# A change to a kernel

A Trainium2 kernel in Tile for eight cores. Each change is traced through the code before it is run; then its result is given, and at the end why.

## The inputs

From the reference program:

~~~python
kernel_name = 'mk_seq_preln_d2_jaxref_r8_2c1e12'
~~~

The reference program's inputs, by name, type and shape, before any split over the cores:

~~~text
L0_attn_x: bfloat16 [8, 1024, 128]
L0_attn_q_w: bfloat16 [128, 128]
L0_attn_k_w: bfloat16 [128, 128]
L0_attn_v_w: bfloat16 [128, 128]
L0_attn_o_w: bfloat16 [128, 128]
L0_attn_cs_w1: bfloat16 [32, 128]
L0_attn_cs_b1: bfloat16 [32]
L0_attn_cs_w2: bfloat16 [16, 32]
L0_attn_cs_b2: bfloat16 [16]
L0_attn_decay_params: bfloat16 [16, 8]
L0_ffn_Wg: bfloat16 [8, 128]
L0_ffn_W1: bfloat16 [8, 352, 128]
L0_ffn_W2: bfloat16 [8, 128, 352]
L0_ffn_W3: bfloat16 [8, 352, 128]
L1_attn_Win: bfloat16 [128, 128]
L1_attn_b_in: bfloat16 [128]
L1_attn_Wg: bfloat16 [128, 128]
L1_attn_bg: bfloat16 [128]
L1_attn_Wout: bfloat16 [128, 128]
L1_attn_bout: bfloat16 [128]
L1_attn_convw: bfloat16 [128, 3]
L1_attn_convb: bfloat16 [128]
L1_attn_A: bfloat16 [128, 16]
L1_attn_Wb: bfloat16 [128, 16]
L1_attn_bb: bfloat16 [16]
L1_attn_Wc: bfloat16 [128, 16]
L1_attn_bc: bfloat16 [16]
L1_attn_Wdt: bfloat16 [128, 128]
L1_attn_bdt: bfloat16 [128]
L1_ffn_gate_w: bfloat16 [8, 128]
L1_ffn_gate_bias: bfloat16 [8]
L1_ffn_w1: bfloat16 [8, 128, 128]
L1_ffn_w3: bfloat16 [8, 128, 128]
L1_ffn_w2: bfloat16 [8, 128, 128]
L1_ffn_sw1: bfloat16 [256, 128]
L1_ffn_sw3: bfloat16 [256, 128]
L1_ffn_sw2: bfloat16 [128, 256]
~~~

## The kernel

This version passes the check below.

~~~python
import numpy as np
from concourse import mybir
BF = mybir.dt.bfloat16
F32 = mybir.dt.float32
I32 = mybir.dt.int32
OP = mybir.AluOpType
AF = mybir.ActivationFunctionType
AX = mybir.AxisListType
P = 128
T = 1024
NE = 8
HID = 352
HOFF = (0, 128, 224)
EPS = 1e-5
def input_shard_spec():
    return {"L0_attn_x": (("core_a", "core_b", "hbm"), None, None)}
def kernel(tc, ins, outs):
    from contextlib import ExitStack
    with ExitStack() as es:
        _Kernel(tc, ins, outs, es).run()
class _Kernel:
    def __init__(self, tc, ins, outs, es):
        self.tc, self.nc, self.ins, self.out = tc, tc.nc, ins, outs[0]
        self.es = es
        ent = es.enter_context
        self.cp = ent(tc.sbuf_pool(name="consts", bufs=1))
        self.wp = ent(tc.sbuf_pool(name="work", bufs=2))
        self.pp = ent(tc.psum_pool(name="pp", bufs=2))
        self.dp = ent(tc.tile_pool(name="dram", bufs=2, space=mybir_space_dram()))
    def ct(self, shape, dt, name):
        return self.cp.tile(list(shape), dt, name=name)
    def _ps(self, tag, bufs):
        return self.pp.tile([P, 512], F32, name=tag, tag=tag, bufs=bufs)
    def A(self):
        return self._ps("ha", 2)
    def B(self):
        return self._ps("hb", 2)
    def C(self):
        return self._ps("hc", 1)
    def LC(self):
        return self._ps("lc", 1)
    def X(self, which="px"):
        return self._ps(which, 1)
    def mm(self, out, lhsT, rhs, start=True, stop=True):
        return self.nc.tensor.matmul(out, lhsT, rhs, start=start, stop=stop)
    def load(self):
        nc, ins = self.nc, self.ins
        ident = np.eye(P, dtype=np.float32)
        cent = ident - 1.0 / P
        ones = np.full((P, P), 1.0 / P, dtype=np.float32)
        import ml_dtypes
        cst = nc.inline_tensor(np.concatenate([ident, cent, ones], 1).astype(ml_dtypes.bfloat16), name="cst")
        tieb = nc.inline_tensor(np.tile(np.arange(7, -1, -1, dtype=np.int32), (P, 4)), name="tieb")
        x = ins["L0_attn_x"][:, :, :].rearrange("b t d -> (b t) d")
        self.xT = self.ct([P, T], BF, "xT")
        self.cst = self.ct([P, 3 * P], BF, "cstt")
        self.I = self.cst[:, 0:P]
        self.CM = self.cst[:, P : 2 * P]
        self.ONE = self.cst[:, 2 * P : 2 * P + 1]
        nat = {}
        self.nat = nat
        q = nc.sync
        def natload(key, shape):
            t = self.ct(shape, BF, "n_" + key)
            q.dma_start(out=t[:], in_=ins[key][:, :])
            nat[key] = t
        def vec(key, n=P):
            return ins[key][:].rearrange("(p o) -> p o", o=1)
        self.cola = self.ct([P, 4], BF, "cola")
        self.colb = self.ct([P, 32], BF, "colb")
        nc.vector.memset(self.cola[:], 0.0)
        nc.vector.memset(self.colb[:], 0.0)
        q.dma_start_transpose(out=self.xT[:, 0:512], in_=x[0:512, :])
        q.dma_start(out=self.cst[:], in_=cst[:, :])
        natload("L0_attn_k_w", [P, P])
        natload("L0_attn_q_w", [P, P])
        natload("L0_attn_cs_w1", [32, P])
        natload("L0_attn_cs_w2", [16, 32])
        q.dma_start(out=self.cola[:, 0:1], in_=ins["L0_attn_decay_params"][:, :].rearrange("h (e o) -> (h e) o", o=1))
        q.dma_start(out=self.cola[0:32, 1:2], in_=vec("L0_attn_cs_b1"))
        self.b2t = self.ct([16, 1], BF, "b2t")
        q.dma_start(out=self.b2t[:], in_=vec("L0_attn_cs_b2"))
        natload("L0_attn_v_w", [P, P])
        natload("L0_attn_o_w", [P, P])
        natload("L0_ffn_Wg", [8, P])
        natload("L1_ffn_gate_w", [8, P])
        self.tieb = self.ct([P, 32], I32, "tieb")
        q.dma_start(out=self.tieb[:], in_=tieb[:, :])
        q.dma_start_transpose(out=self.xT[:, 512:1024], in_=x[512:1024, :])
        def tload(key, shape, src, name=None):
            t = self.ct(shape, BF, "t_" + (name or key))
            q.dma_start_transpose(out=t[:], in_=src)
            return t
        self.W1 = tload("L0_ffn_W1", [P, NE * HID], ins["L0_ffn_W1"][:, :, :].rearrange("e h d -> (e h) d"))
        self.W3 = tload("L0_ffn_W3", [P, NE * HID], ins["L0_ffn_W3"][:, :, :].rearrange("e h d -> (e h) d"))
        w2 = ins["L0_ffn_W2"][:, :, :].rearrange("e d h -> (e d) h")
        self.W2 = self.ct([P, 3, NE * P], BF, "W2")
        q.dma_start_transpose(out=self.W2[:, 0:2, :], in_=w2[:, 0:256])
        q.dma_start_transpose(out=self.W2[:, 2, :], in_=w2[:, 224:352])
        cb = self.colb
        for c, key in ((2, "L1_attn_b_in"), (3, "L1_attn_bg"), (4, "L1_attn_bout"), (5, "L1_attn_convb"), (6, "L1_attn_bdt")):
            q.dma_start(out=cb[:, c : c + 1], in_=vec(key))
        q.dma_start(out=cb[:, 7:10], in_=ins["L1_attn_convw"][:, :])
        q.dma_start(out=cb[:, 10:26], in_=ins["L1_attn_A"][:, :])
        q.dma_start(out=cb[0:16, 26:27], in_=vec("L1_attn_bb"))
        q.dma_start(out=cb[16:32, 26:27], in_=vec("L1_attn_bc"))
        for k in ("Win", "Wg", "Wout", "Wdt"):
            natload("L1_attn_" + k, [P, P])
        self.wbc = self.ct([P, 32], BF, "wbc")
        q.dma_start(out=self.wbc[:, 0:16], in_=ins["L1_attn_Wb"][:, :])
        q.dma_start(out=self.wbc[:, 16:32], in_=ins["L1_attn_Wc"][:, :])
        gb = ins["L1_ffn_gate_bias"][:].rearrange("(a e) -> a e", a=1)
        self.gbb = self.ct([P, 8], BF, "gbb")
        q.dma_start(out=self.gbb[:], in_=gb.to_broadcast([P, 8]))
        flat = lambda k: ins[k][:, :, :].rearrange("e a b -> (e a) b")
        self.V1 = self.ct([P, NE + 2, P], BF, "V1")
        self.V3 = self.ct([P, NE + 2, P], BF, "V3")
        self.V2 = self.ct([P, NE + 2, P], BF, "V2")
        f2 = lambda ap: ap.rearrange("p e d -> p (e d)")
        q.dma_start_transpose(out=f2(self.V1[:, 0:8, :]), in_=flat("L1_ffn_w1"))
        q.dma_start_transpose(out=f2(self.V3[:, 0:8, :]), in_=flat("L1_ffn_w3"))
        q.dma_start_transpose(out=f2(self.V2[:, 0:8, :]), in_=flat("L1_ffn_w2"))
        q.dma_start_transpose(out=f2(self.V1[:, 8:10, :]), in_=ins["L1_ffn_sw1"][:, :])
        q.dma_start_transpose(out=f2(self.V3[:, 8:10, :]), in_=ins["L1_ffn_sw3"][:, :])
        q.dma_start_transpose(out=self.V2[:, 8:10, :], in_=ins["L1_ffn_sw2"][:, :])
    def prep1(self):
        nc, nat = self.nc, self.nat
        act = nc.scalar.activation
        warm = self.ct([P, 1], F32, "warm")
        nc.vector.memset(warm[:], 0.0)
        act(out=warm[:], in_=warm[:], func=AF.Silu)
        self.mhalf = self.ct([P, 8], F32, "mhalf")
        nc.vector.memset(self.mhalf[:], -0.5)
        self.ca = self.ct([P, 4], F32, "ca")
        nc.vector.tensor_copy(self.ca[:], self.cola[:])
        I = self.I
        ps = self.B()
        for i, k in enumerate(("q", "k")):
            self.mm(ps[:, i * P : (i + 1) * P], nat[f"L0_attn_{k}_w"][:], I)
        self.mm(ps[:, 256:288], nat["L0_attn_cs_w1"][:], I[0:32, 0:32])
        self.mm(ps[:, 288:296], nat["L0_ffn_Wg"][:], I[0:8, 0:8])
        self.mm(ps[:, 296:304], nat["L1_ffn_gate_w"][:], I[0:8, 0:8])
        self.qk = self.ct([P, 304], BF, "qk")
        nc.vector.tensor_copy(self.qk[:], ps[:, 0:304])
        self.qT, self.kT, self.csT = self.qk[:, 0:P], self.qk[:, P : 2 * P], self.qk[:, 256:288]
        self.WgT, self.gwT = self.qk[:, 288:296], self.qk[:, 296:304]
        E16 = I[0:16, 0:16].rearrange("k (h o) -> k h o", o=1).to_broadcast([16, 16, 8])
        e16 = self.ct([16, P], BF, "e16")
        nc.vector.tensor_copy(e16[:].rearrange("k (h e) -> k h e", e=8), E16)
        ps = self.B()
        self.mm(ps[0:32, 0:128], nat["L0_attn_cs_w2"][:], e16[:])
        self.mm(ps[:, 128:129], e16[:], self.b2t[:])
        self.cs2 = self.ct([32, P], BF, "cs2")
        nc.vector.tensor_copy(self.cs2[:], ps[0:32, 0:128])
        self.hb2 = self.ct([P, 1], F32, "hb2")
        nc.vector.tensor_scalar(out=self.hb2[:], in0=ps[:, 128:129], scalar1=0.5, scalar2=None, op0=OP.mult)
        self.base = self.ct([P, 3], F32, "base")
        act(out=self.base[:, 0:1], in_=self.ca[:, 0:1], func=AF.Tanh, scale=0.5)
        nc.vector.tensor_scalar(out=self.base[:, 1:2], in0=self.base[:, 0:1], scalar1=0.05, scalar2=0.05, op0=OP.mult, op1=OP.add)
        nc.vector.tensor_scalar(out=self.base[:, 2:3], in0=self.base[:, 0:1], scalar1=0.55, scalar2=0.55, op0=OP.mult, op1=OP.add)
        Rrep = I.rearrange("k (h f o) -> k f h o", f=8, o=1).to_broadcast([P, 8, 16, 8])
        self.vrepw = self.ct([P, 8, P], BF, "vrepw")
        for g in range(2):
            pv = self.A()
            self.mm(pv[:].rearrange("p (f h e) -> p f h e", f=4, e=8), nat["L0_attn_v_w"][:], Rrep[:, 4 * g : 4 * g + 4])
            nc.scalar.copy(out=self.vrepw[:, 4 * g : 4 * g + 4, :].rearrange("p f m -> p (f m)"), in_=pv[:])
        self.owr = self.ct([P, 8, 16, 8], BF, "owr")
        ow = nat["L0_attn_o_w"][:].rearrange("d (h f o) -> d f h o", f=8, o=1).to_broadcast([P, 8, 16, 8])
        nc.vector.tensor_copy(self.owr[:], ow)
        self.orepw = self.ct([P, 8, P], BF, "orepw")
        for g in range(2):
            pv = self.A()
            for f in range(4):
                self.mm(pv[:, f * P : (f + 1) * P], self.owr[:, 4 * g + f].rearrange("d h e -> d (h e)"), I)
            nc.scalar.copy(out=self.orepw[:, 4 * g : 4 * g + 4, :].rearrange("p f m -> p (f m)"), in_=pv[:])
    def prep2(self):
        self.x1 = self.ct([P, T], BF, "x1")
        self.x2 = self.ct([P, T], BF, "x2")
        self.xp = self.ct([P, T + 2], BF, "xp")
        self.z = self.ct([P, T], BF, "z")
        self.gst = self.ct([P, 8], F32, "gst")
        self.hst = self.ct([P, 16], F32, "hst")
    def prep3(self):
        nc, I = self.nc, self.I
        nc.vector.memset(self.W2[0:32, 2, :], 0.0)
    def prep4(self):
        nc, I = self.nc, self.I
        self.cf = self.ct([P, 32], F32, "cf")
        nc.gpsimd.tensor_copy(self.cf[:], self.colb[:])
        self.convd = self.ct([P, 3, P], BF, "convd")
        for k in range(3):
            nc.gpsimd.tensor_scalar(out=self.convd[:, k, :], in0=I, scalar1=self.cf[:, 7 + k : 8 + k], scalar2=None, op0=OP.mult)
        self.gbf = self.ct([P, 2, 8], F32, "gbf")
        nc.gpsimd.tensor_copy(self.gbf[:], self.gbb[:].rearrange("p (o e) -> p o e", o=1).to_broadcast([P, 2, 8]))
        nc.gpsimd.memset(self.xp[:, 0:1], 0.0)
        nc.gpsimd.memset(self.xp[:, T + 1 : T + 2], 0.0)
    def ln(self, x, n, tag, px="px", bufs=2):
        nc, wp = self.nc, self.wp
        J = n // P
        W = 512 if tag == "1" else 256
        pc = self.X(px)
        self.mm(pc[:, 0:n], self.CM, x)
        xc = wp.tile([P, W], BF, name="xc" + tag)
        sq = wp.tile([P, W], BF, name="sq" + tag)
        nc.scalar.copy(out=xc[:, 0:n], in_=pc[:, 0:n])
        nc.scalar.activation(out=sq[:, 0:n], in_=pc[:, 0:n], func=AF.Square)
        pv = self.X(px)
        for j in range(J):
            self.mm(pv[:, j : j + 1], sq[:, j * P : (j + 1) * P], self.ONE)
        v = wp.tile([P, 4], F32, name="lnv" + tag)
        nc.vector.tensor_scalar(out=v[:, 0:J], in0=pv[:, 0:J], scalar1=EPS, scalar2=None, op0=OP.add)
        r = wp.tile([P, 4], BF, name="lnr" + tag)
        nc.gpsimd.tensor_tensor(out=r[:, 0:J], in0=v[:, 0:J], in1=self.mhalf[:, 0:J], op=OP.pow)
        pr = self.X(px)
        for j in range(J):
            self.mm(pr[:, j * P : (j + 1) * P], r[:, j : j + 1].to_broadcast([P, P]), self.I)
        xn = wp.tile([P, W], BF, name="xn" + tag, tag="xn" + tag, bufs=bufs)
        nc.vector.tensor_tensor(out=xn[:, 0:n], in0=xc[:, 0:n], in1=pr[:, 0:n], op=OP.mult)
        return xn
    def pre1(self, c):
        nc, wp = self.nc, self.wp
        act = nc.scalar.activation
        n, t0 = 512, 512 * c
        xn = self.ln(self.xT[:, t0 : t0 + n], n, "1")
        pl = self.X()
        self.mm(pl[0:32, 0:n], self.csT, xn[:])
        pk = self.X("py")
        self.mm(pk[:, 0:n], self.kT, xn[:])
        u = wp.tile([32, n], BF, name="u1")
        act(out=u[:], in_=pl[0:32, 0:n], func=AF.Tanh, bias=self.ca[0:32, 1:2])
        k = wp.tile([P, n], BF, name="k1")
        nc.scalar.copy(out=k[:], in_=pk[:, 0:n])
        pl = self.X()
        self.mm(pl[:, 0:n], self.cs2[:], u[:])
        lam = wp.tile([P, n], F32, name="lam")
        act(out=lam[:], in_=pl[:, 0:n], func=AF.Tanh, scale=0.5, bias=self.hb2[:])
        pq = self.X("py")
        self.mm(pq[:, 0:n], self.qT, xn[:])
        q = wp.tile([P, n], BF, name="q1")
        nc.scalar.copy(out=q[:], in_=pq[:, 0:n])
        nc.vector.tensor_scalar(out=lam[:], in0=lam[:], scalar1=self.base[:, 1:2], scalar2=self.base[:, 2:3], op0=OP.mult, op1=OP.add)
        nc.vector.tensor_scalar(out=lam[:], in0=lam[:], scalar1=0.0, scalar2=0.9995, op0=OP.max, op1=OP.min)
        return [[t[:, 256 * h : 256 * h + 256] for t in (xn, k, q, lam)] for h in range(2)]
    def s1(self, c, xn, k, q, lam):
        nc, wp = self.nc, self.wp
        n, t0 = 256, 256 * c
        po = self.LC()
        b2 = lambda ap: ap.rearrange("p (o t) -> p o t", o=1).to_broadcast([P, 2, n])
        for g in range(4):
            pv = self.A()
            for i in range(2):
                self.mm(pv[:, i * n : (i + 1) * n], self.vrepw[:, 2 * g + i, :], xn)
            vr = wp.tile([P, 2, n], BF, name="vr", bufs=3)
            nc.scalar.copy(out=vr[:].rearrange("p f t -> p (f t)"), in_=pv[:])
            nc.gpsimd.tensor_tensor(out=vr[:], in0=vr[:], in1=b2(k), op=OP.mult)
            S = wp.tile([P, 2, n], BF, name="S", bufs=3)
            for i in range(2):
                f = 2 * g + i
                nc.vector.tensor_tensor_scan(S[:, i, :], lam, vr[:, i, :], 0.0 if c == 0 else self.gst[:, f : f + 1], OP.mult, OP.add)
            if c < 3:
                nc.vector.tensor_copy(self.gst[:, 2 * g : 2 * g + 2], S[:, :, n - 1])
            pr = wp.tile([P, 2, n], BF, name="qS", bufs=2)
            nc.vector.tensor_tensor(out=pr[:], in0=S[:], in1=b2(q), op=OP.mult)
            for i in range(2):
                f = 2 * g + i
                self.mm(po[:, 0:n], self.orepw[:, f, :], pr[:, i, :], start=f == 0, stop=f == 7)
        nc.vector.tensor_tensor(out=self.x1[:, t0 : t0 + n], in0=po[:, 0:n], in1=self.xT[:, t0 : t0 + n], op=OP.add)
    def route(self, xn, n, wT, bias, tag, px="py"):
        nc, wp = self.nc, self.wp
        J = n // P
        sh = [P, J, 8]
        def t(nm, dt=F32):
            return wp.tile([P, 2, 8], dt, name=nm)
        b8 = lambda ap: ap.rearrange("p (j o) -> p j o", o=1).to_broadcast(sh)
        pl = self.X(px)
        for j in range(J):
            self.mm(pl[:, j * 8 : j * 8 + 8], xn[:, j * P : (j + 1) * P], wT)
        plv = pl[:, 0 : J * 8].rearrange("p (j e) -> p j e", e=8)
        m = wp.tile([P, 2], F32, name="rm")
        nc.vector.tensor_reduce(out=m[:, 0:J], in_=plv, axis=AX.X, op=OP.max)
        d = t("rd")
        nc.vector.tensor_tensor(out=d[:, 0:J], in0=plv, in1=b8(m[:, 0:J]), op=OP.subtract)
        th = t("rth")
        nc.scalar.activation(out=th[:, 0:J], in_=d[:, 0:J], func=AF.Tanh, scale=0.5)
        den = t("rden")
        nc.vector.tensor_scalar(out=den[:, 0:J], in0=th[:, 0:J], scalar1=-1.0, scalar2=1.0, op0=OP.mult, op1=OP.add)
        nc.vector.reciprocal(out=den[:, 0:J], in_=den[:, 0:J])
        ex = t("rex")
        nc.vector.scalar_tensor_tensor(out=ex[:, 0:J], in0=th[:, 0:J], scalar=1.0, in1=den[:, 0:J], op0=OP.add, op1=OP.mult)
        Z = wp.tile([P, 2], F32, name="rZ")
        nc.vector.tensor_reduce(out=Z[:, 0:J], in_=ex[:, 0:J], axis=AX.X, op=OP.add)
        rz = wp.tile([P, 2], F32, name="rrz")
        if bias is not None:
            nc.vector.reciprocal(out=rz[:, 0:J], in_=Z[:, 0:J])
            nc.vector.tensor_tensor(out=ex[:, 0:J], in0=ex[:, 0:J], in1=b8(rz[:, 0:J]), op=OP.mult)
            V = t("rV")
            nc.vector.tensor_tensor(out=V[:, 0:J], in0=ex[:, 0:J], in1=bias[:, 0:J], op=OP.add)
        else:
            V = ex
        K = t("rK")
        tb = self.tieb[:, 0 : J * 8].rearrange("p (j e) -> p j e", e=8)
        nc.vector.scalar_tensor_tensor(
            out=K[:, 0:J].bitcast(I32), in0=V[:, 0:J].bitcast(I32), scalar=-8, in1=tb, op0=OP.bitwise_and, op1=OP.bitwise_or
        )
        t8 = t("rt8")
        for j in range(J):
            nc.vector.max(t8[:, j, :], K[:, j, :])
        mk = t("rmk")
        nc.vector.tensor_tensor(out=mk[:, 0:J], in0=K[:, 0:J], in1=t8[:, 0:J, 1:2].to_broadcast(sh), op=OP.is_ge)
        g = wp.tile([P, 2, 8], BF, name="rg")
        if bias is not None:
            nc.vector.tensor_tensor(out=g[:, 0:J], in0=ex[:, 0:J], in1=mk[:, 0:J], op=OP.mult)
        else:
            dn = wp.tile([P, 2], F32, name="rdn")
            nc.vector.tensor_tensor(out=dn[:, 0:J], in0=t8[:, 0:J, 0], in1=t8[:, 0:J, 1], op=OP.add)
            nc.vector.scalar_tensor_tensor(out=dn[:, 0:J], in0=Z[:, 0:J], scalar=1e-20, in1=dn[:, 0:J], op0=OP.mult, op1=OP.add)
            nc.vector.reciprocal(out=rz[:, 0:J], in_=dn[:, 0:J])
            nc.vector.tensor_tensor(out=mk[:, 0:J], in0=ex[:, 0:J], in1=mk[:, 0:J], op=OP.mult)
            nc.vector.tensor_tensor(out=g[:, 0:J], in0=mk[:, 0:J], in1=b8(rz[:, 0:J]), op=OP.mult)
        pt = self.X(px)
        for j in range(J):
            self.mm(pt[0:8, j * P : (j + 1) * P], g[:, j, :], self.I)
        gs = wp.tile([8, 256], BF, name="gs")
        nc.scalar.copy(out=gs[:, 0:n], in_=pt[0:8, 0:n])
        gd = self.dp.tile([8, 256], BF, name="gd")
        nc.sync.dma_start(out=gd[:, 0:n], in_=gs[:, 0:n])
        G = wp.tile([P, 8, 256], BF, name="G" + tag, tag="G" + tag, bufs=2)
        nc.sync.dma_start(out=G[:, :, 0:n], in_=gd[:, 0:n].rearrange("(o a) b -> o a b", o=1).to_broadcast([P, 8, n]))
        return G
    def pre2(self, c):
        xn = self.ln(self.x1[:, 256 * c : 256 * c + 256], 256, "2", "py", bufs=4)
        return xn, self.route(xn, 256, self.WgT, None, "2")
    def s2(self, c, xn, G):
        nc, wp = self.nc, self.wp
        act = nc.scalar.activation
        n, t0 = 256, 256 * c
        po = self.C()
        for e in range(NE):
            nc.gpsimd.tensor_tensor(out=G[:, e, :], in0=G[:, e, :], in1=xn[:], op=OP.mult)
        for r in range(12):
            ej = [divmod(2 * r + i, 3) for i in range(2)]
            w = lambda W, e, j: W[:, e * HID + HOFF[j] : e * HID + HOFF[j] + P]
            pa = self.A()
            for i, (e, j) in enumerate(ej):
                self.mm(pa[:, i * n : (i + 1) * n], w(self.W1, e, j), xn[:])
            s = wp.tile([P, 512], BF, name="sil2", bufs=3)
            act(out=s[:], in_=pa[:], func=AF.Silu)
            pb = self.B()
            for i, (e, j) in enumerate(ej):
                self.mm(pb[:, i * n : (i + 1) * n], w(self.W3, e, j), G[:, e, :])
            h = wp.tile([P, 512], BF, name="h2", bufs=3)
            nc.vector.tensor_tensor(out=h[:], in0=s[:], in1=pb[:], op=OP.mult)
            for i, (e, j) in enumerate(ej):
                self.mm(po[:, 0:n], self.W2[:, j, e * P : (e + 1) * P], h[:, i * n : (i + 1) * n], start=r + i == 0, stop=r == 11 and i == 1)
        nc.vector.tensor_tensor(out=self.x2[:, t0 : t0 + n], in0=po[:, 0:n], in1=self.x1[:, t0 : t0 + n], op=OP.add)
    def post2(self, c):
        nc, wp = self.nc, self.wp
        act = nc.scalar.activation
        n, t0 = 256, 256 * c
        xn3 = self.ln(self.x2[:, t0 : t0 + n], n, "3")
        pw = self.X()
        self.mm(pw[:, 0:n], self.nat["L1_attn_Win"][:], xn3[:])
        self.mm(pw[:, n : 2 * n], self.nat["L1_attn_Wg"][:], xn3[:])
        act(out=self.xp[:, 1 + t0 : 1 + t0 + n], in_=pw[:, 0:n], func=AF.Identity, bias=self.cf[:, 2:3])
        act(out=self.z[:, t0 : t0 + n], in_=pw[:, n : 2 * n], func=AF.Silu, bias=self.cf[:, 3:4])
    def pre3(self, t0, n):
        nc, wp = self.nc, self.wp
        act = nc.scalar.activation
        pu = self.X()
        for k in range(3):
            self.mm(pu[:, 0:n], self.convd[:, k, :], self.xp[:, t0 + k : t0 + k + n], start=k == 0, stop=k == 2)
        u = wp.tile([P, 256], BF, name="u3")
        act(out=u[:, 0:n], in_=pu[:, 0:n], func=AF.Silu, bias=self.cf[:, 5:6])
        pb = self.X()
        self.mm(pb[0:32, 0:n], self.wbc[:], u[:, 0:n])
        self.mm(pb[:, 256 : 256 + n], self.nat["L1_attn_Wdt"][:], u[:, 0:n])
        bc = wp.tile([32, 256], BF, name="bc")
        act(out=bc[:, 0:n], in_=pb[0:32, 0:n], func=AF.Identity, bias=self.cf[0:32, 26:27])
        bcd = self.dp.tile([32, 256], BF, name="bcd")
        nc.sync.dma_start(out=bcd[:, 0:n], in_=bc[:, 0:n])
        rep = wp.tile([P, 32, 256], BF, name="rep", bufs=2)
        for h in range(2):
            for q in range(2):
                i = q * 16 + 8 * h
                nc.sync.dma_start(
                    out=rep[:, i : i + 8, 0:n],
                    in_=bcd[i : i + 8, 0:n].rearrange("(o a) b -> o a b", o=1).to_broadcast([P, 8, n]),
                )
        dt = wp.tile([P, 256], F32, name="dt3", bufs=4)
        act(out=dt[:, 0:n], in_=pb[:, 256 : 256 + n], func=AF.Softplus, bias=self.cf[:, 6:7])
        du = wp.tile([P, 256], BF, name="du3", bufs=4)
        nc.gpsimd.tensor_tensor(out=du[:, 0:n], in0=dt[:, 0:n], in1=u[:, 0:n], op=OP.mult)
        dA = wp.tile([P, 16, 256], F32, name="dA", bufs=2)
        for i in range(16):
            act(out=dA[:, i, 0:n], in_=dt[:, 0:n], func=AF.Exp, scale=self.cf[:, 10 + i : 11 + i])
        return rep, dA, du
    def s3(self, t0, n, rep, dA, du):
        nc, wp = self.nc, self.wp
        act = nc.scalar.activation
        first = t0 == 0
        py = self.LC()
        db = du[:, 0:n].rearrange("p (o t) -> p o t", o=1).to_broadcast([P, 2, n])
        for g in range(4):
            for i in range(2):
                B = rep[:, 4 * g + 2 * i : 4 * g + 2 * i + 2, 0:n]
                nc.gpsimd.tensor_tensor(out=B, in0=B, in1=db, op=OP.mult)
            h = wp.tile([P, 4, 256], BF, name="h3", bufs=3)
            for i in range(4):
                s = 4 * g + i
                nc.vector.tensor_tensor_scan(
                    h[:, i, 0:n], dA[:, s, 0:n], rep[:, s, 0:n], 0.0 if first else self.hst[:, s : s + 1], OP.mult, OP.add
                )
            if t0 + n < T:
                nc.vector.tensor_copy(self.hst[:, 4 * g : 4 * g + 4], h[:, :, n - 1])
            Cr = rep[:, 16 + 4 * g : 20 + 4 * g, 0:n]
            nc.vector.tensor_tensor(out=Cr, in0=Cr, in1=h[:, :, 0:n], op=OP.mult)
            for i in range(4):
                s = 4 * g + i
                self.mm(py[:, 0:n], self.I, rep[:, 16 + s, 0:n], start=s == 0, stop=s == 15)
        ys = wp.tile([P, 256], BF, name="ys")
        nc.vector.tensor_tensor(out=ys[:, 0:n], in0=py[:, 0:n], in1=self.z[:, t0 : t0 + n], op=OP.mult)
        po = self.LC()
        self.mm(po[:, 0:n], self.nat["L1_attn_Wout"][:], ys[:, 0:n])
        x3 = wp.tile([P, 256], BF, name="x3")
        nc.vector.scalar_tensor_tensor(
            out=x3[:, 0:n], in0=po[:, 0:n], scalar=self.cf[:, 4:5], in1=self.x2[:, t0 : t0 + n], op0=OP.add, op1=OP.add
        )
        return x3
    def pre4(self, t0, n, x3):
        xn = self.ln(x3[:, 0:n], n, "4", "py", bufs=3)
        return xn, self.route(xn, n, self.gwT, self.gbf, "4")
    def s4(self, t0, n, x3, xn, G):
        nc, wp = self.nc, self.wp
        act = nc.scalar.activation
        J = n // P
        po = self.C()
        pov = po[:, 0 : J * P].rearrange("p (j d) -> p j d", d=P)
        for j in range(J):
            self.mm(pov[:, j, :], x3[:, j * P : (j + 1) * P], self.I, start=j == 0, stop=False)
        for e in range(0, NE, 2):
            xb = xn[:, 0:n].rearrange("p (o t) -> p o t", o=1).to_broadcast([P, 2, n])
            nc.gpsimd.tensor_tensor(out=G[:, e : e + 2, 0:n], in0=G[:, e : e + 2, 0:n], in1=xb, op=OP.mult)
        for e0 in (8, 0, 2, 4, 6):
            pa = self.A()
            for i in range(2):
                self.mm(pa[:, i * n : (i + 1) * n], self.V1[:, e0 + i, :], xn[:, 0:n])
            s = wp.tile([P, 512], BF, name="sil4", bufs=2)
            act(out=s[:, 0 : 2 * n], in_=pa[:, 0 : 2 * n], func=AF.Silu)
            pb = self.B()
            for i in range(2):
                self.mm(pb[:, i * n : (i + 1) * n], self.V3[:, e0 + i, :], G[:, e0 + i, 0:n] if e0 < NE else xn[:, 0:n])
            h = wp.tile([P, 512], BF, name="h4", bufs=2)
            nc.vector.tensor_tensor(out=h[:, 0 : 2 * n], in0=s[:, 0 : 2 * n], in1=pb[:, 0 : 2 * n], op=OP.mult)
            for i in range(2):
                for j in range(J):
                    self.mm(
                        pov[:, j, :], h[:, i * n + j * P : i * n + (j + 1) * P], self.V2[:, e0 + i, :],
                        start=False, stop=e0 == 6 and i == 1 and j == J - 1,
                    )
        src = wp.tile([P, J, P], BF, name=f"snd{J}")
        nc.scalar.copy(out=src[:], in_=pov)
        self.emit_out(t0 // P, J, src)
    def emit_out(self, j0, J, src):
        nc, tc = self.nc, self.tc
        dst = self.wp.tile([P, 8, J, P], BF, name=f"every{J}", bufs=1)[:]
        with tc.collective(replica_groups=[list(range(8))], shared_outs=[dst], sems=1) as cc:
            (recv,) = cc.sems
            cc.remote_dma_broadcast_einops(dst, src[:], remote_sem=recv, repeat="R p j f -> S p R j f")
            cc.wait_inc(recv, 16, acquire=[dst])
        o = self.out[:, :, :].rearrange("b (j p) d -> p b j d", p=P)
        for j in range(J):
            nc.sync.dma_start(out=o[:, :, j0 + j, :], in_=dst[:, :, j, :])
    def run(self):
        self.load()
        self.prep1()
        self.prep2()
        ch = ((0, 128), (128, 256), (384, 256), (640, 256), (896, 128))
        p1, p2, p3, p4 = {}, {}, {}, {}
        def a1(c):
            p1[2 * c], p1[2 * c + 1] = self.pre1(c)
        def m1(c):
            self.s1(c, *p1.pop(c))
        def a2(c):
            p2[c] = self.pre2(c)
        def m2(c):
            self.s2(c, *p2.pop(c))
            self.post2(c)
        def a3(c):
            p3[c] = self.pre3(*ch[c])
        def m3(c):
            x3 = self.s3(*ch[c], *p3.pop(c))
            p4[c] = (x3, *self.pre4(*ch[c], x3))
        def m4(c):
            self.s4(*ch[c], *p4.pop(c))
        a1(0)
        m1(0)
        a1(1)
        a2(0)
        m1(1)
        self.prep3()
        a2(1)
        m1(2)
        self.prep4()
        a2(2)
        m1(3)
        m2(0)
        a3(0)
        a2(3)
        m2(1)
        a3(1)
        m3(0)
        m2(2)
        a3(2)
        m3(1)
        m4(0)
        m2(3)
        a3(3)
        a3(4)
        m3(2)
        m4(1)
        m3(3)
        m4(2)
        m3(4)
        m4(3)
        m4(4)
def mybir_space_dram():
    import concourse.bass as bass
    return bass.MemoryType.DRAM
~~~

## The check

Each version is built for the chip and then run in the instruction-level simulator with its race detector on. The run must end, and the outputs must be finite and agree with the reference within bounds. A version can fail by a data race, a semaphore race, a deadlock, NaN or inf, wrong values, a read of memory that it has not written, or a refusal by the build. The simulator fills memory that was never written with NaN and refuses most reads of bytes that still belong to an earlier tile. Tile gives a tile its slot at its first write; tiles of one tag take their slots in the order in which the code first writes them, while other ready work may be reordered; a deadlock over slots is found when the kernel is built.

## Change 1, to the kernel above

~~~diff
--- before.py
+++ after.py
@@ -200,22 +200,22 @@
         W = 512 if tag == "1" else 256
         pc = self.X(px)
         self.mm(pc[:, 0:n], self.CM, x)
+        pr = self.X("py") if n > 256 else pc
+        o = 0 if n > 256 else 256
+        sq = wp.tile([P, W], BF, name="sq" + tag)
+        nc.scalar.activation(out=sq[:, 0:n], in_=pc[:, 0:n], func=AF.Square)
         xc = wp.tile([P, W], BF, name="xc" + tag)
-        sq = wp.tile([P, W], BF, name="sq" + tag)
         nc.scalar.copy(out=xc[:, 0:n], in_=pc[:, 0:n])
-        nc.scalar.activation(out=sq[:, 0:n], in_=pc[:, 0:n], func=AF.Square)
-        pv = self.X(px)
-        for j in range(J):
-            self.mm(pv[:, j : j + 1], sq[:, j * P : (j + 1) * P], self.ONE)
+        for j in range(J):
+            self.mm(pr[:, o + j : o + j + 1], sq[:, j * P : (j + 1) * P], self.ONE)
         v = wp.tile([P, 4], F32, name="lnv" + tag)
-        nc.vector.tensor_scalar(out=v[:, 0:J], in0=pv[:, 0:J], scalar1=EPS, scalar2=None, op0=OP.add)
+        nc.vector.tensor_scalar(out=v[:, 0:J], in0=pr[:, o : o + J], scalar1=EPS, scalar2=None, op0=OP.add)
         r = wp.tile([P, 4], BF, name="lnr" + tag)
         nc.gpsimd.tensor_tensor(out=r[:, 0:J], in0=v[:, 0:J], in1=self.mhalf[:, 0:J], op=OP.pow)
-        pr = self.X(px)
-        for j in range(J):
-            self.mm(pr[:, j * P : (j + 1) * P], r[:, j : j + 1].to_broadcast([P, P]), self.I)
+        for j in range(J):
+            self.mm(pr[:, o + j * P : o + (j + 1) * P], r[:, j : j + 1].to_broadcast([P, P]), self.I)
         xn = wp.tile([P, W], BF, name="xn" + tag, tag="xn" + tag, bufs=bufs)
-        nc.vector.tensor_tensor(out=xn[:, 0:n], in0=xc[:, 0:n], in1=pr[:, 0:n], op=OP.mult)
+        nc.vector.tensor_tensor(out=xn[:, 0:n], in0=xc[:, 0:n], in1=pr[:, o : o + n], op=OP.mult)
         return xn
     def pre1(self, c):
         nc, wp = self.nc, self.wp
@@ -330,14 +330,15 @@
     def pre2(self, c):
         xn = self.ln(self.x1[:, 256 * c : 256 * c + 256], 256, "2", "py", bufs=4)
         return xn, self.route(xn, 256, self.WgT, None, "2")
-    def s2(self, c, xn, G):
+    def s2(self, c, half, xn, G, po=None):
         nc, wp = self.nc, self.wp
         act = nc.scalar.activation
         n, t0 = 256, 256 * c
-        po = self.C()
-        for e in range(NE):
+        if half == 0:
+            po = self.C()
+        for e in range(4 * half, 4 * half + 4):
             nc.gpsimd.tensor_tensor(out=G[:, e, :], in0=G[:, e, :], in1=xn[:], op=OP.mult)
-        for r in range(12):
+        for r in range(6 * half, 6 * half + 6):
             ej = [divmod(2 * r + i, 3) for i in range(2)]
             w = lambda W, e, j: W[:, e * HID + HOFF[j] : e * HID + HOFF[j] + P]
             pa = self.A()
@@ -352,6 +353,8 @@
             nc.vector.tensor_tensor(out=h[:], in0=s[:], in1=pb[:], op=OP.mult)
             for i, (e, j) in enumerate(ej):
                 self.mm(po[:, 0:n], self.W2[:, j, e * P : (e + 1) * P], h[:, i * n : (i + 1) * n], start=r + i == 0, stop=r == 11 and i == 1)
+        if half == 0:
+            return xn, G, po
         nc.vector.tensor_tensor(out=self.x2[:, t0 : t0 + n], in0=po[:, 0:n], in1=self.x1[:, t0 : t0 + n], op=OP.add)
     def post2(self, c):
         nc, wp = self.nc, self.wp
@@ -386,9 +389,15 @@
                     out=rep[:, i : i + 8, 0:n],
                     in_=bcd[i : i + 8, 0:n].rearrange("(o a) b -> o a b", o=1).to_broadcast([P, 8, n]),
                 )
-        dt = wp.tile([P, 256], F32, name="dt3", bufs=4)
-        act(out=dt[:, 0:n], in_=pb[:, 256 : 256 + n], func=AF.Softplus, bias=self.cf[:, 6:7])
-        du = wp.tile([P, 256], BF, name="du3", bufs=4)
+        w = wp.tile([P, 256], F32, name="w3")
+        nc.scalar.copy(out=w[:, 0:n], in_=pb[:, 256 : 256 + n])
+        return u, rep, w
+    def exp3(self, t0, n, u, rep, w):
+        nc, wp = self.nc, self.wp
+        act = nc.scalar.activation
+        dt = wp.tile([P, 256], F32, name="dt3", bufs=2)
+        act(out=dt[:, 0:n], in_=w[:, 0:n], func=AF.Softplus, bias=self.cf[:, 6:7])
+        du = wp.tile([P, 256], BF, name="du3", bufs=2)
         nc.gpsimd.tensor_tensor(out=du[:, 0:n], in0=dt[:, 0:n], in1=u[:, 0:n], op=OP.mult)
         dA = wp.tile([P, 16, 256], F32, name="dA", bufs=2)
         for i in range(16):
@@ -482,44 +491,57 @@
             self.s1(c, *p1.pop(c))
         def a2(c):
             p2[c] = self.pre2(c)
-        def m2(c):
-            self.s2(c, *p2.pop(c))
+        def ma(c):
+            p2[c] = self.s2(c, 0, *p2[c])
+        def mb(c):
+            self.s2(c, 1, *p2.pop(c))
             self.post2(c)
         def a3(c):
             p3[c] = self.pre3(*ch[c])
+        def e3(c):
+            p3[c] = self.exp3(*ch[c], *p3[c])
         def m3(c):
             x3 = self.s3(*ch[c], *p3.pop(c))
             p4[c] = (x3, *self.pre4(*ch[c], x3))
         def m4(c):
             self.s4(*ch[c], *p4.pop(c))
         a1(0)
+        a1(1)
         m1(0)
-        a1(1)
         a2(0)
         m1(1)
+        a2(1)
         self.prep3()
-        a2(1)
+        self.prep4()
+        ma(0)
+        mb(0)
+        a3(0)
         m1(2)
-        self.prep4()
         a2(2)
+        ma(1)
+        e3(0)
+        m3(0)
+        mb(1)
+        a3(1)
+        m4(0)
         m1(3)
-        m2(0)
-        a3(0)
         a2(3)
-        m2(1)
-        a3(1)
-        m3(0)
-        m2(2)
+        ma(2)
+        e3(1)
+        m3(1)
+        mb(2)
         a3(2)
-        m3(1)
-        m4(0)
-        m2(3)
+        m4(1)
+        ma(3)
+        e3(2)
+        m3(2)
+        mb(3)
         a3(3)
+        m4(2)
+        e3(3)
+        m3(3)
         a3(4)
-        m3(2)
-        m4(1)
-        m3(3)
-        m4(2)
+        e3(4)
         m3(4)
         m4(3)
         m4(4)
~~~

### Trace

1. Diff, in order.
- `ln`: drops tiles `pv` and the late `pr`. Statistics and broadcast go to `pr`: a `py` bank at offset 0 for n=512, or `pc` at column 256 for smaller n. `sq` now precedes `xc`.
- `s2`: gains `half` and `po`; `G` products and rounds are split 4+4 experts and 6+6 rounds; `po` (tag `hc`) lives across two calls.
- `pre3`: ends with a copy into new tile `w3` and returns `u, rep, w`. `exp3` does Softplus, `du` and `dA`; `dt3` and `du3` go from 4 to 2 bufs.
- `run`: new closures `ma`, `mb`, `e3`, and a reordered call list.

2. `ln`, n=256, columns. `self.mm(pc[:, 0:n], self.CM, x)` fills 0:256. With o=256, statistics land in columns 256 and 257; the broadcast writes 256:384 and 384:512. The end is exactly 512 fp32, one bank. For n=128, J=1 and o=256, so the broadcast ends at 384. Nothing crosses the tile.

3. Does the statistics matmul, with start=True in the same bank, destroy the centred values? The Trainium skill's PSUM page says `first_mm` clears written bits over the bank, not data, and data stays readable by VectorE and ScalarE. No later matmul accumulates onto 0:256: every one in `ln` is start=True, stop=True on its own columns. The second statistic (257) clears the bit of 256 without touching its value, and 256 is not accumulated again.

4. Can a PE write into 256:258 meet the ScalarE copy of 0:256 in the same bank? That would be a collision on bank and quadrant even at disjoint columns. The order as written is `sq`, `xc` copy, then matmul. All three accesses name one tile, `pc`, and Tile serializes any same-bank pair of two engines within a tensor. The matmul therefore waits for the copy as well as for `sq`. Likewise the broadcast overwrites 256:258 only after `v` has read it; besides that write-after-read, the data chain v → r → broadcast gives the same order.

5. `ln`, n=512. `pr = self.X("py")` gets its slot at the first statistics matmul, columns 0 to 3; the broadcast then fills 0:512 over them, again after `v` is read through `r`. Could `py` deadlock with `px`? `pc` (px) is released by `sq` and `xc`, neither of which needs a later slot. `pr` is released by the `xn` multiply. After that `pre1` first writes `pl` (px) and `pk` (py). In the second `a1`, `pr` follows the first call's `pq`, whose reader is the `q1` copy. No holder waits for its successor.

6. New operand legality in `ln`: `tensor_scalar` reads one PSUM input; the final multiply takes `xc` from SBUF and `pr` from PSUM, one PSUM tensor. GpSimd `pow` reads `v` and `mhalf`, both SBUF.

7. `s2` split. half=0: r=0..5, 2r+i = 0..11, divmod by 3 gives experts 0..3, and `G` is multiplied for e 0..3. half=1: r=6..11, units 12..23, experts 4..7, `G` e 4..7. Each expert is scaled exactly once before use. `start=r + i == 0` fires only at r=0,i=0; stop at r=11,i=1. `ma` passes `(c,0,xn,G)` and stores three values; `mb` passes `(c,1,xn,G,po)`. The signatures agree.

8. Does anything use `hc` while `po` is open? Users are `s2` half 0 and `s4`. Between ma(0), mb(0): none. ma(1)..mb(1): e3(0), m3(0), which use `lc` and `py`. ma(2)..mb(2): e3(1), m3(1). ma(3)..mb(3): e3(2), m3(2). m4(0), m4(1), m4(2) each fall after an `mb`. The bank stays private, so its written bits survive the gap.

9. `exp3`. `w` copies `pb[:, 256:256+n]`, written by the Wdt matmul; Softplus then adds the same bias `cf[:, 6:7]`. The remaining tail still builds `dA` and returns `rep, dA, du`, matching `s3`. ScalarE writing fp32 `w3` to SBUF is legal.

10. Slots under the new order. `xn1/k1/q1/lam`: two `a1` calls before m1(0), two bufs. `G2`: a2(0) and a2(1) hold both; a2(2) comes after mb(0), a2(3) after mb(1). `xn2` has 4. `u3`, `w3`: each a3(c) meets e3(c) before a3(c+1). `rep`, `dA`, `dt3`, `du3`: m3(c) precedes a3(c+1) or e3(c+1). For c=0: a3(0), e3(0), m3(0), a3(1). Last: m3(3), a3(4), e3(4), m3(4). `x3` and `G4`: m3(3) and m3(4) precede m4(3), two live in two bufs, after m4(2). `xn4` has 3. No slot cycle.

11. Data before use. a3(1) reads xp 128..385, tokens 127..384; post2(1) reaches 511. a3(2) reads tokens 383..640 after mb(2), reaching 767. a3(3) reads 639..896 after mb(3). a3(0) reads column 0, zeroed by `prep4`, which now precedes mb(0) and creates `cf` before `post2` needs it. `prep3` zeroes the W2 overlap before ma(0). `gst` sees m1 0,1,2,3 and `hst` sees m3 0..4 in order. `gbf` and `convd` exist before a3(0). a2(2) follows m1(2), a2(3) follows m1(3).

12. Output. m4(0) moves before m1(3), but the m4 order 0..4 is kept, identical on all cores. All `dma_start_transpose` calls stay in `load`, ahead on the sync queue, and Tile serializes transposes against remote sends. `every2` is reused with bufs=1 through the same collective sequence. How `tc.collective` tells peers that the buffer is free is not printed.

13. Space: `w3` adds 2048 bytes per partition; `dt3` saves 2048 and `du3` 1024. PSUM remains 2+2+1+1+1+1 = 8 banks.

14. Weighing: no fault was found. The riskiest access is the statistics matmul into `pc[:, 256:258]` beside the ScalarE read of 0:256; the shared tile, serialized per bank with `xc` traced ahead of the matmul, closes it. The next is `po` held over `m3`, closed by `s3` using `self.LC()`. The forecast is a pass, with the unprinted collective as residual doubt.

Verdict before the run: it passes the check (chance of passing: 86 in 100).

### Result

The version passed the check.

## Why change 1 passed

A near version deadlocked:

~~~text
concourse.bass_interp.DeadlockException: Deadlock detected!
Tile hc_1503 (needed by I-1504, InstMatmult from kernel.py::45) is waiting for a slot of tag 'hc' (without tag= or offset=, a tile's tag is its name) of pool 'pp' (bufs=1); all of that tag's slots are held by hc_1291.
Tile h4_1541 (needed by I-1542, InstTensorTensor from kernel.py::462) is waiting for a slot of tag 'h4' (without tag= or offset=, a tile's tag is its name) of pool 'work' (bufs=2); all of that tag's slots are held by h4_1517, h4_1529.
[cut]
~~~

From that version to this one:

~~~diff
--- before.py
+++ after.py
@@ -524,4 +524,5 @@
         mb(1)
         a3(1)
+        m4(0)
         m1(3)
         a2(3)
@@ -529,17 +530,16 @@
         e3(1)
         m3(1)
-        m4(0)
         mb(2)
         a3(2)
+        m4(1)
         ma(3)
         e3(2)
         m3(2)
-        m4(1)
         mb(3)
         a3(3)
+        m4(2)
         e3(3)
         m3(3)
         a3(4)
-        m4(2)
         e3(4)
         m3(4)
~~~

It holds because `hc` has one slot (`return self._ps("hc", 1)`), and no `s4` falls between an `ma` and its `mb`. After the split, the `po` first written in `ma(c)` stays live through the stop matmul and the `x2` addition in `mb(c)`. `s4` also takes `po = self.C()`. Here `m4(0)` stands after `mb(1)` and before `ma(2)`, `m4(1)` after `mb(2)` and before `ma(3)`, and `m4(2)` after `mb(3)`.

The near version put `m4(0)` between `m3(1)` and `mb(2)`, inside the open `ma(2)`..`mb(2)` pair, and `m4(1)` likewise between `m3(2)` and `mb(3)`. Its message says `hc_1503`, needed by an InstMatmult, waits while `hc_1291` holds every `hc` slot. Likely `hc_1291` is the `po` of `ma(2)`, and `hc_1503` that of `m4(0)`. The holder is freed only by `mb(2)`, which is written later and cannot run ahead: its `pa` and `pb` take tags `ha` and `hb`, whose tiles are first written in code order, behind those of `m4(0)`. The `h4` wait likely follows: two `h4` tiles wait for matmuls into the missing `po`, so a third finds no slot.

The rule, slots given in written order at first write, comes from the check's text; the message confirms the wait. The kernel before the change ran all of `s2` in one call, so no `s4` could fall inside.

On a chip. No chip run of this version is shown, and a pass in the simulator leaves that open.

The trace in hindsight. The forecast was right. Step 8 decided it: it asked what else takes `hc` while `po` is open and found that m4(0), m4(1), m4(2) "each fall after an `mb`". For `m4(0)` and `m4(1)` the near version lacked it: each stood after an earlier `mb`, but also after the next `ma`, inside the open pair. Step 14 ranked the `ln` bank access first and closed the `hc` risk by "`s3` using `self.LC()`", which is only half of it; the other half is the position of the `m4` calls, given in step 8. Step 12 left the collective's handling of buffer reuse open; the run settles it for the simulator only, and it was no part of this change.

To carry over. When a function that holds a one-slot PSUM tag is split into two calls, list every other user of that tag and check that none is written between the call that opens the tile and the call that releases it.
